# A change to a kernel

A Trainium2 kernel in raw Bass. Each change is traced through the code before it is run; then its result is given, and at the end why.

## The inputs

The reference program's inputs, by name, type and shape:

~~~text
x: float32 [4, 1024, 256]
ctx_768: float32 [4, 64, 192]
L0_xattn_Wq1: float32 [256, 1024]
L0_xattn_Wk1: float32 [256, 1024]
L0_xattn_Wv1: float32 [256, 1024]
L0_xattn_Wo1: float32 [1024, 256]
L0_xattn_bo1: float32 [256]
L0_xattn_Wq2: float32 [256, 1024]
L0_xattn_Wk2: float32 [192, 1024]
L0_xattn_Wv2: float32 [192, 1024]
L0_xattn_Wo2: float32 [1024, 256]
L0_xattn_bo2: float32 [256]
L0_xattn_Wp: float32 [256, 2048]
L0_xattn_bp: float32 [2048]
L0_xattn_W2: float32 [1024, 256]
L0_xattn_b2: float32 [256]
L0_xattn_g1: float32 [256]
L0_xattn_be1: float32 [256]
L0_xattn_g2: float32 [256]
L0_xattn_be2: float32 [256]
L0_xattn_g3: float32 [256]
L0_xattn_be3: float32 [256]
~~~

## The kernel

This version passes the check below. Parts that the changes do not touch are left out, as marked.

~~~python
from collections import namedtuple
from contextlib import ExitStack
import concourse.bass as bass
from concourse import mybir
from concourse.alu_op_type import AluOpType as ALU
F32 = mybir.dt.float32
F32R = mybir.dt.float32r
ACT = mybir.ActivationFunctionType
AX = mybir.AxisListType
PART = 128
# ... lines 11 to 23 stand in the diff
"""
Semaphores = namedtuple("Semaphores", SEMAPHORES.split())
class Waits:
    def __init__(self, engine):
        self.engine, self.seen = engine, {}
    def wait_ge(self, semaphore, value):
        if self.seen.get(semaphore.name, 0) < value:
            self.engine.wait_ge(semaphore, value)
            self.seen[semaphore.name] = value
def numbered(keys):
    return {key: i + 1 for i, key in enumerate(keys)}
def block_kernel(nc, x, ctx, Wq1, Wk1, Wv1, Wo1, bo1, Wq2, Wk2, Wv2, Wo2, bo2, Wp, bp, W2, b2,
                 g1, be1, g2, be2, g3, be3, out):
    B, N, DIM = x.shape
    M, CD = ctx.shape[1:]
    INNER = Wq1.shape[1]
    DH = 64
    HEADS = INNER // DH
# ... lines 42 to 45 left out
    KT = DIM // PART
    PAIRS = HEADS // 2
    TILES = N // PART
    CHUNKS = N // BANK
    TPC = BANK // PART
    FT = FF // PART
    CREST = CD - PART
    NCH = B * CHUNKS
    GROUPS_B = PAIRS // 4
    GROUPS = B * GROUPS_B
    BC = PAIRS * CHUNKS
    NC = B * BC
    PRING = PAIRS + 1
    ARING = 3
    NT = B * TILES
    ROUNDS = NC * TILES
# ... lines 62 to 64 left out
    with stack:
# ... lines 66 to 75 left out
        cols = sb("cols", [PART, 6, KT])
# ... lines 77 to 79 left out
        hT = sb("hT", [PART, 2, KT, N], F32R)
# ... lines 81 to 86 left out
        rs1 = sb("rs1", [PART, TILES])
# ... lines 88 to 94 left out
        (oT, pT, vT, acc, qk1, sums, qk0, shift, maxima, raw_qk, wqk, raw_v, wv, wo1) = overlay(
# ... lines 96 to 104 left out
            ("raw_qk", [2, KT, PART], F32),
            ("wqk", [2, 2, 2, KT, PART], F32R),
            ("raw_v", [KT, BANK], F32),
            ("wv", [2, KT, BANK], F32R),
            ("wo1", [PAIRS, DIM], F32))
        qk = (qk0, qk1)
        (wkv2, wq2, wq2T, _, keys2, kv2, wo2, ctx_sb, ctxT) = overlay(
            ("wkv2", [2, 2, INNER], F32),
            ("wq2", [KT, INNER], F32),
            ("wq2T", [PAIRS, DIM], F32),
            ("oT_last", [N], F32),
            ("keys2", [B, KT, INNER], F32),
            ("kv2", [2, PAIRS, B * M], F32),
            ("wo2", [PAIRS, DIM], F32),
            ("ctx_sb", [2, CD], F32),
            ("ctxT", [2, B, M], F32))
        (values2,) = overlay(("values2", [B // 2, PAIRS, 2, DIM], F32))
        QF = 2 * FF // 4
        (wp0, wp1, wp2, wp3, _, crossB, valuesB_lo, turned_lo0, turned_lo1, w2, _, turned_lo2, _, valuesA, valuesA_lo, _,
         crossA, probs0, probs1, probs2, nmax2, lsum2, rsum2, _, turned0, turned1, turned2, valuesB) = overlay(
            *((f"wp{q}", [2, KT, 2, QF // 2], F32R) for q in range(4)),
            ("oT_rest", [N], F32),
            ("crossB", [2, KT, INNER], F32R),
# ... lines 128 to 136 left out
            ("crossA", [2, KT, INNER], F32R),
# ... lines 138 to 143 left out
        (wp0_in, wp1_in, wp2_in, wp3_in, _, w2_in) = overlay(
            *((f"wp{q}_in", [2, KT, 2, QF // 2], F32) for q in range(4)), ("before_w2", [9 * N], F32),
# ... lines 146 to 164 left out
        banks = {"S0a": SC[0][:, 0:BANK], "S0b": SC[0][:, BANK:], "S1a": SC[1][:, 0:BANK],
                 "S1b": SC[1][:, BANK:], "T0": FS[:, 0:BANK], "T1": FS[:, BANK:], "PV": PX[:, 0:BANK], "PJ": PX[:, BANK:]}
        keys2_dram = nc.dram_tensor("keys2_all", (PART, B, KT * INNER), F32, kind="Internal").ap()
        values2_dram = nc.dram_tensor("values2_all", (PART, B // 2, PAIRS, 2, DIM), F32, kind="Internal").ap()
        x1_dram = nc.dram_tensor("x_middle1", (B - 1, PART, TILES, DIM), F32, kind="Internal").ap()
# ... lines 170 to 176 stand in the diff
        ORDER = [0, B - 1, *range(1, B - 1)]
        FORDER = [(i + NCH // 2) % NCH for i in range(NCH)]
        TURNS = [(norm, i) for norm in (1, 2, 3) for i in range(NCH)]
# ... lines 180 to 188 stand in the diff
               [(2, TILES * (b - 1) + t) for t in range(TILES) if b] + [(1, TILES * (b + 1) + t) for t in range(TILES)]]
            + [(2, TILES * (B - 2) + t) for t in range(TILES)]
            + [key for i in range(NT + 3) for key in
               [(3, i - 3)] * (i >= 3) + [(2, TILES * (B - 1) + i)] * (i < TILES)])
        root_of = numbered([(1, b) for b in range(B)] + [(2, 0), (2, B - 1), (2, B), (3, 0), (3, 1)])
        root2 = {cc: root_of[(2, 0) if ORDER[cc // CHUNKS] < B - 1 else (2, B - 1 + cc % CHUNKS)] for cc in range(NCH)}
        bias_of = numbered([(1, t) for t in range(NT)] + [(2, i) for i in range(NT)])
        qk_of = numbered((P, u) for P in range(B * PAIRS) for u in (0, 2, 1, 3))
        def rows_there(key):
            return ((s.ln_rows_a, TPC * rows_of_a[key]) if key in rows_of_a
                    else (s.ln_rows, TPC * rows_of_v[key]))
        def turned_by(key, k=KT - 1):
            return KT * turn_of[key] + k + 1
        def xf_loads(n):
            return n // 4 + (1 if n % 4 < CHUNKS else 0) - (1 if n >= NCH else 0)
        def summed_by(C):
            return C // 2 + 1 if C < NC - 2 else NC // 2 + C - (NC - 2)
        def weights_of(P):
# ... lines 207 to 214 stand in the diff
        def next_part(C, n):
            return C, n // CHUNKS, n % CHUNKS
        def passed(C, t, half, head):
            return 2 * TILES * C + 2 * (CHUNKS * t + half) + head + 1
        def next_norm(b, c):
            return (1, CHUNKS * (b + 1) + c) if b + 1 < B else (2, c)
        def slot(C):
            P, c = divmod(C, CHUNKS)
            (b, n), D = divmod(C, BC), C // (4 * CHUNKS)
            jobs = [("max", C + 1, "T1")] if C + 1 < NC else []
            between = []
            if n - BC + 4 in range(CHUNKS if b + 1 < B else 1):
                between += [("ln", next_norm(b, n - BC + 4), k) for k in range(KT)]
# ... lines 228 to 231 left out
            through = ("PV", "T0") if between and between[0][0] == "ln" else ("PV", "S0b", "S1a")
# ... lines 233 to 242 left out
        def _(e):
            need = Waits(e)
            free = dict.fromkeys(banks, ((s.const, 0),))
            def bank_free(*names):
                for name in names:
                    for semaphore, value in free[name]:
                        need.wait_ge(semaphore, value)
            def turn_half(key, k, bank):
                need.wait_ge(*rows_there(key))
                need.wait_ge(s.const, 2)
                bank_free(bank)
                for j in range(TPC):
                    last = e.transpose(banks[bank][:, j * PART:(j + 1) * PART],
                                       xn[:, j, k * PART:(k + 1) * PART], ident[:, :])
                last.then_inc(s.ln_turned, 1)
                free[bank] = ((s.hT_lo, turned_by(key, k)),)
            def turn_norm(key, through=("T0", "T1")):
                for k, bank in enumerate(through):
                    turn_half(key, k, bank)
            def normed(key):
                need.wait_ge(s.hT_hi, turned_by(key))
                need.wait_ge(s.hT_lo, turned_by(key))
            def context_turn():
                for a in range(2):
                    for k, rows_k in ((0, PART), (1, CREST)):
                        bank = f"T{k}"
                        need.wait_ge(s.ctx_loaded, 16)
# ... lines 270 to 272 left out
                                    ident[:, :]).then_inc(s.ctx_turned, 1)
                        free[bank] = ((s.ctx_copied, 2 * a + k + 1),)
            def context_product(n):
                i, p = divmod(n, PAIRS)
# ... lines 277 to 289 stand in the diff
                        bank = ("PV", "PJ")[h]
                        need.wait_ge(s.wq2_loaded, 16)
                        bank_free(bank)
                        for j in range(4):
                            p = 4 * h + j
                            last = e.transpose(banks[bank][:, j * PART:(j + 1) * PART],
                                               wq2[:, k, p * PART:(p + 1) * PART], ident[:, :])
                        last.then_inc(s.wq2_turned, 1)
# ... lines 298 to 304 stand in the diff
                        r = slice(head * DH, (head + 1) * DH)
                        last = e.matmul(banks[bank][:, k * B * M:(k + 1) * B * M], wq2T[r, p, k * PART:(k + 1) * PART],
                                        kv2[r, 0, p, :], start=True, stop=True)
                last.then_inc(s.keys2_product, 1)
                for semaphore, bank in zip((s.keys2_v, s.keys2_a), fold_banks(p)):
                    free[bank] = ((semaphore, p + 1),)
            def fold_values(n):
                half, b2 = divmod(n, B // 2)
                need.wait_ge(s.wo2_loaded, 16)
# ... lines 314 to 320 stand in the diff
                                        wo2[r, p, :], start=True, stop=True)
                last.then_inc(s.values2_product, 1)
                for semaphore, bank in zip((s.values2_v, s.values2_a), fold_banks(n + PAIRS)):
                    free[bank] = ((semaphore, n + 1),)
            def project_qk(P, u, bank="PJ"):
# ... lines 326 to 329 left out
                for i, (w, h) in enumerate(TERMS):
                    for k in range(KT):
                        last = e.matmul(banks[bank], wqk[:, P % 2, w, kind, k, :],
                                        hT[:, h, k, c * BANK:(c + 1) * BANK],
                                        start=(i == k == 0), stop=(i == 2 and k == KT - 1))
                last.then_inc(s.qk_projected, 1)
                free[bank] = ((s.split_lo, qk_of[P, u]),)
            def project_v(D, jt, bank="PJ"):
# ... lines 338 to 340 left out
                for i, (h, w) in enumerate(TERMS):
                    for k in range(KT):
                        last = e.matmul(banks[bank], hT[:, h, k, jt * PART:(jt + 1) * PART], wv[:, w, k, :],
                                        start=(i == k == 0), stop=(i == 2 and k == KT - 1))
                last.then_inc(s.v_projected, 1)
                free[bank] = ((s.v_copied, TILES * D + jt + 1),)
            def first_score(C, t, half, head):
# ... lines 348 to 352 left out
                q0, r = c * BANK + t * PART, slice(head * DH, (head + 1) * DH)
# ... lines 354 to 358 left out
                free[bank] = ((s.row_max, passed(C, t, half, head)),)
            def turn_max(C, bank):
                need.wait_ge(s.max_in, C + 1)
# ... lines 362 to 364 left out
                free[bank] = ((s.shift_in, C + 1),)
            def score(R, part, head):
                C, jt = R // TILES, R % TILES
                P, c = C // CHUNKS, C % CHUNKS
                bank, r = SC[R % 2][:, head * BANK:(head + 1) * BANK], slice(head * DH, (head + 1) * DH)
                if part < len(TERMS):
                    for u in (2 + c, jt // TPC):
                        need.wait_ge(s.split_hi, qk_of[P, u])
                        need.wait_ge(s.split_lo, qk_of[P, u])
                    if part == 0:
                        bank_free(f"S{R % 2}" + "ab"[head])
                    h, w = TERMS[part]
                    queries, keys = slice(c * BANK, (c + 1) * BANK), slice(jt * PART, (jt + 1) * PART)
                    e.matmul(bank, qk[P % 2][r, 2 + h, keys], qk[P % 2][r, w, queries], start=(part == 0), stop=False)
                else:
# ... lines 380 to 382 left out
                    free[f"S{R % 2}" + "ab"[head]] = ((s.exponential, R + 1),)
            def attend(R):
# ... lines 385 to 388 left out
                bank = "S0a" if C + 1 < NC else "PV"
# ... lines 390 to 396 left out
                if jt == TILES - 1:
                    free[bank] = ((s.oT_written, C + 1),)
            def sum_keys(C, bank="PJ"):
# ... lines 400 to 406 left out
                free[bank] = ((s.sum_copied, C + 1),)
            def sum_two(C, bank):
# ... lines 409 to 417 left out
                free[bank] = ((s.sum_copied, C + 2),)
            def out1(b, t, bank="PJ"):
# ... lines 420 to 426 left out
                free[bank] = ((s.x1_added, TILES * b + t + 1),)
            def whole_array(jobs):
                for job in jobs:
# ... lines 430 to 437 left out
                    else:
                        turn_half(*job[1:])
            def score2(i):
                j, half_n = i // TILES, i // TPC % 2
                for half in range(2):
                    bank = f"S{i % 2}" + "ab"[half]
                    normed((2, i // TPC))
                    need.wait_ge(s.keys2_hi, KT * (j + 1))
                    if j:
                        need.wait_ge(s.keys2_lo, KT * j)
                    else:
                        need.wait_ge(s.keys2_lo_v, KT)
                    bank_free(bank)
                    for n, (h, w) in enumerate(TERMS):
                        for k in range(KT):
                            last = e.matmul(banks[bank], hT[:, h, k, i % TILES * PART:(i % TILES + 1) * PART],
                                            keys_hl[j % 2][:, w, k, half * BANK:(half + 1) * BANK],
                                            start=(n == k == 0), stop=(n == 2 and k == KT - 1))
                    last.then_inc(s.scored2, 1)
                free[f"S{i % 2}a"] = ((s.exp2_first, i + 1),)
                free[f"S{i % 2}b"] = ((s.soft_sub, i + 1),)
            def turn2(i):
                for half in range(2):
# ... lines 461 to 468 left out
                    free[bank] = ((s.p2T_v, 2 * i + half + 1),)
            def out2(i):
# ... lines 471 to 483 left out
                free[bank] = ((s.x2_added, i + 1),)
            def ffn_up(c, f):
                i = c * FT + f
                q, o = f * 4 // FT, f % (FT // 4) * PART
                for which, bank in ((1, ("S0a", "S1a")[f % 2]), (0, ("S0b", "S1b")[f % 2])):
# ... lines 489 to 491 left out
                    for term, (w, h) in enumerate(TERMS):
                        for k in range(KT):
                            last = e.matmul(banks[bank], wp[q][:, w, k, which, o:o + PART],
                                            hT[:, h, k, (c % 2) * BANK:(c % 2 + 1) * BANK],
                                            start=(term == k == 0), stop=(term == 2 and k == KT - 1))
                    last.then_inc(s.up_product, 1)
                    free[bank] = ((s.gelu if which else s.gated, i + 1),)
            def ffn_down(c, j):
# ... lines 500 to 508 left out
                last.then_inc(s.down_product, 1)
                free[bank] = ((s.y_added, TPC * c + j + 1),)
            context_turn()
# ... lines 512 to 521 stand in the diff
                fold_values(n)
            for i in range(0, TILES, 2):
                for o in range(2):
                    for head in range(2):
# ... lines 526 to 528 left out
            turn_max(0, "T1")
            project_qk(1, 0, "S1a")
            project_qk(1, 2, "S1b")
            for C in range(NC):
                for jt in range(TILES):
                    for part in range(len(TERMS) + 1):
                        for head in range(2):
                            score(TILES * C + jt, part, head)
                    if C + 1 < NC:
                        for head in range(2):
                            first_score(*next_part(C + 1, jt), head)
                if C == NC - 1:
                    sum_keys(C - 1, "T0")
                elif C and C % 2 == 0:
                    sum_two(C - 2, "T0")
# ... lines 544 to 546 left out
            for i in range(NT + 3):
# ... lines 548 to 553 left out
                if i % TPC in (2, 3) and i // TPC + 1 < NCH:
                    turn_half((2, i // TPC + 1), i % TPC - 2, ("PJ", "PV")[i % 2])
# ... lines 556 to 559 left out
                if i == 1:
                    sum_keys(NC - 1, "T0")
                if i == NT:
                    turn_norm((3, 0), ("S0a", "S0b"))
            for c in range(NCH + 1):
                for f in range(FT):
                    if c < NCH:
                        ffn_up(c, f)
                    if f == 5 and c + 1 < NCH:
                        turn_norm((3, c + 1))
# ... lines 570 to 572 left out
        def _(e):
            need = Waits(e)
            def ln_stats(src, mv_of, key):
                n, slot = stat_of[key], key[1] % TILES
                need.wait_ge(s.ln_agg, n - TILES if n > TILES else 0)
                e.bn_stats(stats[:, slot, :], src).then_inc(s.ln_stats, 1)
                need.wait_ge(s.ln_stats, n)
                e.bn_aggr(mv_of, stats[:, slot, :]).then_inc(s.ln_agg, 1)
            def stats1(b, t):
                need.wait_ge(x_loaded[b % 2], 16 * (b // 2 + 1))
                ln_stats(xres[:, b % 2, t, :], mv1[:, t, :], (1, TILES * b + t))
            def ln_inverse(rs, root):
                need.wait_ge(s.ln_root, root_of[root])
                e.reciprocal(rs, sd[:, 0:rs.shape[-1]]).then_inc(s.ln_rstd, 1)
            def negate_means(mv, b):
                need.wait_ge(s.ln_turned, KT * CHUNKS * b)
                e.tensor_scalar(negmean[:, :], mv, -1.0, None, ALU.mult).then_inc(s.ln_negated, 1)
            def ln_rows(key, root, src, mv, rs, slots=range(TPC)):
                need.wait_ge(s.ln_rstd, root)
                need.wait_ge(s.ln_turned, KT * turn_of[key])
                for j in slots:
                    e.tensor_scalar(xn[:, j, :], src(j), mv[:, j, 0:1], rs[:, j:j + 1],
                                    ALU.subtract, ALU.mult).then_inc(s.ln_rows, 1)
            def norm1(i):
                t0 = i * TPC
                ln_rows((1, i), root_of[1, 0], lambda j: xres[:, 0, t0 + j, :], mv1[:, t0:t0 + TPC], rs1[:, t0:t0 + TPC])
            def norm2(i, slots):
                t0 = TILES * ORDER[i // CHUNKS] + TPC * (i % CHUNKS)
                need.wait_ge(xf_loaded[i % 4], 16 * xf_loads(i))
                ln_rows((2, i), root2[i], lambda j: xf[:, i % 4, j, :], mv2[:, t0:t0 + TPC], rs2[:, t0:t0 + TPC], slots)
            def norm3(i, slots=range(TPC)):
                t0 = TPC * FORDER[i]
                need.wait_ge(xf_loaded[i % 4], 16 * xf_loads(NCH + i))
                ln_rows((3, i), root_of[3, int(t0 >= NT - TILES)], lambda j: xf[:, i % 4, j, :], mv3[:, t0:t0 + TPC],
                        rs3[:, t0:t0 + TPC], slots)
            def turn_half(key, k, bank):
                hi, lo = (hT[:, w, k, key[1] % 2 * BANK:(key[1] % 2 + 1) * BANK] for w in range(2))
                need.wait_ge(s.hT_hi, turned_by(key, k))
                if (key, k) in full_v:
                    need.wait_ge(s.cols_loaded, 96)
                    which = key[0] - 1
                    e.tensor_scalar(banks[bank], banks[bank], cols[:, 2 * which, k:k + 1],
                                    cols[:, 2 * which + 1, k:k + 1], ALU.mult, ALU.add).then_inc(s.hT_full_v, 1)
                    need.wait_ge(s.hT_full_v, full_v[key, k])
                else:
                    need.wait_ge(s.hT_full, full_a[key, k])
                e.tensor_tensor(lo, banks[bank], hi.bitcast(F32), ALU.subtract).then_inc(s.hT_lo, 1)
            def turn_norm(key, through=("T0", "T1")):
                for k, bank in enumerate(through):
                    turn_half(key, k, bank)
            def context_turn():
                bpt = PART // M
                for a in range(2):
                    for k, rows_k in ((0, PART), (1, CREST)):
                        need.wait_ge(s.ctx_turned, 2 * a + k + 1)
# ... lines 628 to 638 stand in the diff
                e.tensor_scalar(keys2[:, :, :, p * PART:p * PART + DH],
                                banks[fold_banks(p)[0]].rearrange("p (k b m) -> p b k m", k=KT, b=B), SCALE, None, ALU.mult
                                ).then_inc(s.keys2_v, 1)
            def fold_values(n):
# ... lines 643 to 645 left out
                e.tensor_copy(values2[:, b2, 2 * half:2 * half + 2, 0, :],
                              banks[fold_banks(n + PAIRS)[0]].rearrange("p (o n) -> p o n", o=2)).then_inc(s.values2_v, 1)
            def split_qk(P, u, bank="PJ"):
                kind, c = (1 if u < 2 else 0), u % 2
                span = slice(c * BANK, (c + 1) * BANK)
                need.wait_ge(s.split_hi, qk_of[P, u])
                hi, lo = (qk[P % 2][:, 2 * kind + w, span] for w in range(2))
                e.scalar_tensor_tensor(lo, banks[bank], SCALE if kind == 0 else 1.0, hi.bitcast(F32),
                                       ALU.mult, ALU.subtract).then_inc(s.split_lo, 1)
            def row_max(C, t, half, head):
                need.wait_ge(first_scored[head], TILES * C + CHUNKS * t + half + 1)
                need.wait_ge(s.max_in, C)
                e.tensor_reduce(nmax[:, head, t, half:half + 1], banks[PASS_BANKS[head][half]], AX.X, ALU.max,
                                negate=True).then_inc(s.row_max, 1)
            def gather_max(C):
                need.wait_ge(s.row_max, passed(C, TPC - 1, CHUNKS - 1, 1))
                need.wait_ge(s.max_turned, C)
                need.wait_ge(s.const, 8)
                e.tensor_reduce(maxima[:, :].rearrange("p (h n) -> p h n", h=2)[:, :, 0:TPC], nmax[:, :, :, :], AX.X,
                                ALU.min).then_inc(s.max_in, 1)
# ... lines 666 to 672 left out
            def invert_sums(C, halves=(0, 1)):
                part = slice(halves[0] * BANK // 2, (halves[-1] + 1) * BANK // 2)
                need.wait_ge(s.sum_copied, C + 1)
                e.reciprocal(sums[:, C % 2, part], sums[:, C % 2, part]).then_inc(s.sum_inverse, len(halves))
            def out1(b, t, bank="PJ"):
# ... lines 678 to 682 left out
                ln_stats(xres[:, b % 2, t, :], mv2[:, TILES * b + t, :], (2, TILES * b + t))
            def whole_array(jobs):
                for job in jobs:
# ... lines 686 to 691 left out
                    elif job[0] == "ln":
                        turn_half(*job[1:])
            def split_keys(k, half):
                hi, lo = (keys_hl[0][:, w, k, half * BANK:(half + 1) * BANK] for w in range(2))
                need.wait_ge(s.keys2_hi, k + 1)
                last = e.tensor_tensor(lo, lo.bitcast(F32), hi.bitcast(F32), ALU.subtract)
                if half:
                    last.then_inc(s.keys2_lo_v, 1)
# ... lines 700 to 706 left out
            def exponential2(i):
# ... lines 708 to 715 left out
                if i % TPC in (2, 3) and i // TPC + 1 < NCH:
                    turn_half((2, i // TPC + 1), i % TPC - 2, ("PJ", "PV")[i % 2])
                need.wait_ge(s.soft_max, i + 1)
                need.wait_ge(s.turned2, 2 * (i - 2) if i >= 3 else 0)
                need.wait_ge(s.max_turned, NC)
                e.tensor_tensor(P3[:, HB:], s3[:, HB:], nm[:, HB:].unsqueeze(2).to_broadcast([PART, HB, M]), ALU.add
                                ).then_inc(s.soft_sub, 1)
            def turn2(i):
                need.wait_ge(s.attended, ROUNDS)
                need.wait_ge(s.summed, summed_by(NC - 1))
                need.wait_ge(s.out2_product, max(i - 2, 0))
                for half in range(2):
                    hi, lo = (part[:, 4 * half:4 * half + 4, :].rearrange("p j n -> p (j n)") for part in turned[i % 3])
                    need.wait_ge(s.p2T_a, 2 * i + half + 1)
                    e.tensor_tensor(lo, banks[f"T{half}"], hi.bitcast(F32), ALU.subtract).then_inc(s.p2T_v, 1)
            def out2(i):
# ... lines 732 to 737 left out
                ln_stats(rows_of, mv3[:, i, :], (3, i))
# ... lines 739 to 752 left out
                need.wait_ge(s.down_product, TPC * c + j + 1)
                need.wait_ge(s.bias3_added, c + 1)
                e.tensor_tensor(xf[:, c % 4, j, :], banks[("PV", "PJ")[j % 2]][:, 0:DIM], xf[:, c % 4, j, :],
                                ALU.add).then_inc(s.y_added, 1)
# ... lines 757 to 775 stand in the diff
                fold_values(n)
            for i in range(TILES):
                for head in range(2):
                    row_max(*next_part(0, i), head)
            gather_max(0)
            make_shift(0, "T1")
            split_qk(1, 0, "S1a")
            split_qk(1, 2, "S1b")
            for C in range(NC):
                b, n = divmod(C, BC)
                if C + 1 < NC:
                    for i in range(TILES):
                        for head in range(2):
# ... lines 789 to 800 stand in the diff
                if n == BC - 6:
                    if b + 1 < B:
                        ln_inverse(rs1[:, :], (1, b + 1))
                        negate_means(mv1[:, :, 0], b + 1)
                    else:
                        ln_inverse(rs2[:, 0:NT - TILES], (2, 0))
                        negate_means(mv2[:, TILES * ORDER[0]:TILES * (ORDER[0] + 1), 0], b + 1)
                if C == NC - 1:
                    split_keys(1, 1)
                    invert_sums(C - 1)
                whole_array(slot(C))
            for i in range(NT + 3):
# ... lines 813 to 824 left out
                if i in (1, 2):
                    invert_sums(NC - 1, (i - 1,))
                if i in (TPC + 1, 2 * TPC + 1):
                    c = i // TPC + 1
                    ln_inverse(rs2[:, NT - TILES + i - TPC - 1:NT - TILES + i - 1], (2, B - 3 + c))
# ... lines 830 to 832 left out
                if i == NT - 4:
                    ln_inverse(rs3[:, 0:NT - TILES], (3, 0))
                if i in (NT - 2, NT - 1):
                    norm3(0, (2 * (i - NT + 2), 2 * (i - NT + 2) + 1))
                if i == NT:
                    turn_norm((3, 0), ("S0a", "S0b"))
            ln_inverse(rs3[:, NT - TILES:], (3, 1))
            for c in range(NCH + 1):
                for f in range(FT):
# ... lines 842 to 845 left out
                    if f == 5 and c + 1 < NCH:
                        turn_norm((3, c + 1))
# ... lines 848 to 850 left out
        def _(e):
            need = Waits(e)
            def ln_root(var, root, stat):
                need.wait_ge(s.ln_agg, stat_of[stat])
                need.wait_ge(s.const, 3)
                need.wait_ge(s.ln_rstd, root_of[root] - 1)
                e.activation(sd[:, 0:var.shape[-1]], var, ACT.Sqrt, bias=eps[:, 0:1]).then_inc(s.ln_root, 1)
            def norm_rows(key, src, rs, t0):
                need.wait_ge(s.ln_negated, root_of[key[0], key[1] // CHUNKS] - 1 if key[0] == 1 else B)
                need.wait_ge(s.ln_rstd, root_of[key[0], key[1] // CHUNKS])
                need.wait_ge(s.ln_turned, KT * turn_of[key])
# ... lines 862 to 869 left out
            def norm1(i):
                b, t0 = i // CHUNKS, i % CHUNKS * TPC
                norm_rows((1, i), lambda j: xres[:, b % 2, t0 + j, :], rs1, t0)
# ... lines 873 to 891 left out
            def turn_half(key, k, bank):
                which, c = key[0] - 1, key[1] % 2
                g, b = cols[:, 2 * which, k:k + 1], cols[:, 2 * which + 1, k:k + 1]
                need.wait_ge(s.ln_turned, turned_by(key, k))
                need.wait_ge(s.cols_loaded, 96)
                hT_free(key)
                e.activation(hT[:, 0, k, c * BANK:(c + 1) * BANK], banks[bank], ACT.Identity, bias=b, scale=g
                             ).then_inc(s.hT_hi, 1)
                if (key, k) in full_a:
                    need.wait_ge(s.hT_hi, turned_by(key, k))
                    e.activation(banks[bank], banks[bank], ACT.Identity, bias=b, scale=g).then_inc(s.hT_full, 1)
            def turn_norm(key, through=("T0", "T1")):
# ... lines 904 to 912 stand in the diff
                        need.wait_ge(s.wq2_turned, 2 * k + h + 1)
                        e.copy(wq2T[:, 4 * h:4 * h + 4, k * PART:(k + 1) * PART],
                               banks[("PV", "PJ")[h]].rearrange("p (j n) -> p j n", j=4)).then_inc(s.wq2T_in, 1)
            def fold_keys(p):
                need.wait_ge(s.keys2_product, p + 1)
                need.wait_ge(s.ctx_product, 2 * PAIRS)
                e.activation(keys2[:, :, :, p * PART + DH:(p + 1) * PART],
                             banks[fold_banks(p)[1]].rearrange("p (k b m) -> p b k m", k=KT, b=B), ACT.Copy, scale=SCALE
                             ).then_inc(s.keys2_a, 1)
            def fold_values(n):
# ... lines 923 to 925 left out
                e.copy(values2[:, b2, 2 * half:2 * half + 2, 1, :],
# ... lines 927 to 934 left out
            def copy_v(D, jt, bank="PJ"):
# ... lines 936 to 940 left out
                e.copy(vT[:, v_slot(D, jt), :], banks[bank]).then_inc(s.v_copied, 1)
# ... lines 942 to 950 left out
            def write_oT(C):
# ... lines 952 to 957 left out
                e.copy(oT[:, P % PRING, c * BANK:(c + 1) * BANK], banks["S0a" if C + 1 < NC else "PV"]).then_inc(s.oT_written, 1)
            def copy_sums(C, bank="PJ"):
                need.wait_ge(s.summed, summed_by(C))
                need.wait_ge(s.oT_scaled, C - 1)
                e.copy(sums[:, C % 2, :], banks[bank]).then_inc(s.sum_copied, 1)
            def copy_two(C, bank):
                need.wait_ge(s.summed, summed_by(C))
                for o in range(2):
                    need.wait_ge(s.oT_scaled, max(C + o - 1, 0))
                    for r in range(4):
                        g = 2 * o + r // 2
                        last = e.copy(sums[r * DH // 2:(r + 1) * DH // 2, o, :],
                                      banks[bank][g * DH // 2:(g + 1) * DH // 2, :])
                    last.then_inc(s.sum_copied, 1)
            def whole_array(jobs):
                for job in jobs:
# ... lines 974 to 977 left out
                    elif job[0] == "ln":
                        turn_half(*job[1:])
            def split_keys(j, k):
                hi, lo = (keys_hl[j % 2][:, w, k, :] for w in range(2))
                need.wait_ge(s.keys2_loaded, 16 * (j + 1))
                e.copy(hi, lo.bitcast(F32)).then_inc(s.keys2_hi, 1)
            def split_values(j, half):
                hi, lo = (part[:, 4 * half:4 * half + 4, :] for part in values[j % 2])
# ... lines 986 to 988 left out
                e.copy(hi, lo.bitcast(F32)).then_inc(s.values2_hi, 1)
            def exponential2(i):
# ... lines 991 to 996 left out
                need.wait_ge(s.max_turned, NC)
# ... lines 998 to 1004 left out
            def turn2(i):
                need.wait_ge(s.out2_product, max(i - 2, 0))
                for half in range(2):
                    need.wait_ge(s.turned2, 2 * i + half + 1)
                    e.copy(turned[i % 3][0][:, 4 * half:4 * half + 4, :].rearrange("p j n -> p (j n)"),
                           banks[f"T{half}"]).then_inc(s.p2T_a, 1)
            def ffn_up(c, f):
# ... lines 1012 to 1020 left out
                e.copy(uT[c % 2][:, 0, f, :], u_full[:, i % 3, :]).then_inc(s.u_hi, 1)
            def fetch_table(function, n):
                need.wait_ge(s.const, 3)
                e.activation(fetched[:, n:n + 1], eps[:, 0:1], function)
            fetch_table(ACT.Sqrt, 0)
            for n in range(2 * PAIRS):
                context_product(n)
# ... lines 1028 to 1037 stand in the diff
                fold_values(n)
            for i in range(TILES):
                copy_v(0, i, ("S0a", "S0b", "S1a", "S1b")[i % 4])
                if i == 1:
# ... lines 1042 to 1044 left out
            for C in range(NC):
                b, n = divmod(C, BC)
                norm_chunk = norm1 if b + 1 < B else norm2
# ... lines 1048 to 1057 left out
                if C == NC - 2:
                    for k in range(KT):
                        split_keys(0, k)
                if C == NC - 1:
                    copy_sums(C - 1, "T0")
                elif C and C % 2 == 0:
                    copy_two(C - 2, "T0")
                write_oT(C)
                whole_array(slot(C))
            for i in range(NT + 3):
                if 0 <= i - 2 < NT:
                    turn2(i - 2)
                if i % TPC in (2, 3) and i // TPC + 1 < NCH:
                    turn_half((2, i // TPC + 1), i % TPC - 2, ("PJ", "PV")[i % 2])
                if i < NT:
                    exponential2(i)
                if i == 1:
                    copy_sums(NC - 1, "T0")
# ... lines 1076 to 1080 left out
                if i % TILES in (3, 4) and i // TILES + 1 < B:
                    split_keys(i // TILES + 1, i % TILES - 3)
                if i == NT - 4:
                    ln_root(mv3[:, 0:NT - TILES, 1], (3, 0), (3, NT - TILES - 1))
                if i == NT:
                    turn_norm((3, 0), ("S0a", "S0b"))
            ln_root(mv3[:, NT - TILES:, 1], (3, 1), (3, NT - 1))
            for c in range(NCH + 1):
                for f in range(FT):
                    if c < NCH:
                        ffn_up(c, f)
                    if f == 5 and c + 1 < NCH:
                        turn_norm((3, c + 1))
        @block.gpsimd
        def _(e):
# ... lines 1096 to 1100 left out
            def split_wqk(P):
                flat = "p i k n -> p (i k n)"
                need.wait_ge(s.wqk_loaded, 32 * (P + 1))
# ... lines 1104 to 1106 left out
            def split_wv(D):
                flat = "p k n -> p (k n)"
                need.wait_ge(s.wv_loaded, 16 * (D + 1))
# ... lines 1110 to 1139 left out
            def scale_oT(C):
                there = oT[:, C // CHUNKS % PRING, C % CHUNKS * BANK:(C % CHUNKS + 1) * BANK]
                need.wait_ge(s.sum_inverse, 2 * (C + 1))
                need.wait_ge(s.oT_written, C + 1)
                e.tensor_tensor(there, there, sums[:, C % 2, :], ALU.mult).then_inc(s.oT_scaled, 1)
            def scale2(i):
                P3 = probs[i % 3][:, :].rearrange("p (h m) -> p h m", h=HEADS)
                need.wait_ge(s.soft_inverse, i + 1)
                e.tensor_tensor(P3, P3, rsum2[:, i % 2, :].unsqueeze(2).to_broadcast([PART, HEADS, M]), ALU.mult
                                ).then_inc(s.scaled2, 1)
            def split_keys(j, k, half):
                hi, lo = (keys_hl[j % 2][:, w, k, half * BANK:(half + 1) * BANK] for w in range(2))
                need.wait_ge(s.keys2_hi, KT * j + k + 1)
                last = e.tensor_tensor(lo, lo.bitcast(F32), hi.bitcast(F32), ALU.subtract)
                if half:
                    last.then_inc(s.keys2_lo, 1)
            def split_values(j, half):
                hi, lo = (part[:, 4 * half:4 * half + 4, :] for part in values[j % 2])
                need.wait_ge(s.values2_hi, 2 * j + half + 1)
                e.tensor_tensor(lo, lo.bitcast(F32), hi.bitcast(F32), ALU.subtract).then_inc(s.values2_lo, 1)
            def split_ffn(n):
# ... lines 1161 to 1163 left out
                if n % 2:
                    part = slice(q * f4, (q + 1) * f4)
                    split_weights(w2_in[:, 1, part], w2[:, 0, part], w2[:, 1, part], s.ffn_split, n)
# ... lines 1167 to 1189 left out
            for C in range(NC):
# ... lines 1191 to 1199 left out
                for jt in range(1, TILES):
                    add_probs(TILES * C + jt)
                    if C == NC - 1 and jt in (2, 4):
                        scale_oT(C - 3 + jt // 2)
            for i in range(NT + 3):
                if i == 3:
                    scale_oT(NC - 1)
# ... lines 1207 to 1214 left out
                if i % TILES in (4, 5) and i // TILES + 1 < B:
                    split_keys(i // TILES + 1, i % TILES - 4, 0)
                    split_keys(i // TILES + 1, i % TILES - 4, 1)
# ... lines 1218 to 1222 left out
        def _(e):
# ... lines 1224 to 1226 left out
            def load_wqk(P):
                need.wait_ge(s.wqk_split, 2 * P)
                for i, w in enumerate((Wq1, Wk1)):
                    e.dma_start(raw_qk[:, i], w.rearrange("(k p) n -> p k n", p=PART)[:, :, weights_of(P)]
                                ).then_inc(s.wqk_loaded, 16)
            def load_wv(D):
                c = D % GROUPS_B * BANK
                need.wait_ge(s.wv_split, 2 * D)
                e.dma_start(raw_v[:, :, :], Wv1.rearrange("(k p) n -> p k n", p=PART)[:, :, c:c + BANK]
                            ).then_inc(s.wv_loaded, 16)
# ... lines 1237 to 1240 left out
            def load_values2(j):
# ... lines 1242 to 1244 left out
                for head in range(2):
                    e.dma_start(values[j % 2][1][head * DH:(head + 1) * DH, :, :].bitcast(F32),
                                values2_dram[half * M:(half + 1) * M, b2, :, head, :]).then_inc(s.values2_loaded, 16)
            def load_x1(i):
                b = ORDER[i // CHUNKS]
                need.wait_ge(s.x1_stored, 16 * (B - 1))
                e.dma_start(xf[:, i % 4], x1_dram[b, :, i % CHUNKS * TPC:(i % CHUNKS + 1) * TPC, :]
                            ).then_inc(xf_loaded[i % 4], 16)
# ... lines 1253 to 1260 stand in the diff
            load_wqk(0)
            for i, v in enumerate((g1, be1, g2, be2, g3, be3)):
                e.dma_start(cols[:, i, :], v.rearrange("(k p) -> p k", p=PART),
                            allow_slow_non_contiguous=True).then_inc(s.cols_loaded, 16)
            e.dma_start(wo2[:, :, :], Wo2.rearrange("(q p) n -> p q n", p=PART)).then_inc(s.wo2_loaded, 16)
# ... lines 1266 to 1274 left out
            need.wait_ge(s.keys2_v, PAIRS)
            e.dma_start(keys2_dram, keys2[:, :, :, :].rearrange("p b k n -> p b (k n)")).then_inc(s.keys2_stored, 16)
            need.wait_ge(s.values2_a, PAIRS // 2 * (B // 2))
            need.wait_ge(s.values2_v, PAIRS // 2 * (B // 2))
            e.dma_start(values2_dram, values2[:, :, :, :, :]).then_inc(s.values2_stored, 16)
            load_x(1)
            for P in range(B * PAIRS):
# ... lines 1282 to 1286 left out
                if P % PAIRS == 1 and b:
# ... lines 1288 to 1290 left out
                    need.wait_ge(s.ln_agg, stat_of[2, TILES * b - 1])
# ... lines 1292 to 1299 left out
            need.wait_ge(s.max_turned, NC)
            load_values2(0)
            need.wait_ge(s.attended, ROUNDS)
            need.wait_ge(s.probs_added, (TILES - 1) * NC)
# ... lines 1304 to 1312 left out
            for i in range(NCH // 2):
# ... lines 1314 to 1322 left out
                need.wait_ge(s.ln_agg, stat_of[3, TPC * (i + 1) - 1])
                load_x1(i + NCH // 2)
            for i in range(NCH):
                b, t0 = ORDER[FORDER[i] // CHUNKS], FORDER[i] % CHUNKS * TPC
                pieces = [slice(0, TPC)] if i + 1 < NCH else [slice(j, j + 1) for j in range(TPC)]
                for part in pieces:
                    need.wait_ge(s.y_added, TPC * i + part.stop)
                    e.dma_start(out[b, (t0 + part.start) * PART:(t0 + part.stop) * PART, :].rearrange(
                        "(t p) d -> p t d", p=PART), xf[:, i % 4, part]).then_inc(s.y_stored, 16)
# ... lines 1332 to 1357 left out
~~~

## The check

Each version is built for the chip and then run in the instruction-level simulator with its race detector on. The run must end, and the outputs must be finite and agree with the reference within bounds. A version can fail by a data race, a semaphore race, a deadlock, NaN or inf, wrong values, a read of memory that it has not written, or a refusal by the build. The simulator fills memory that was never written with NaN and refuses most reads of bytes that still belong to an earlier tile.

## Change 1, to the kernel above

~~~diff
--- before.py
+++ after.py
@@ -11,13 +11,13 @@
 BANK = 512
 EPS = 1e-5
 SEMAPHORES = """
-    x_loaded0 x_loaded1 cols_loaded ctx_loaded wkv2_loaded0 wkv2_loaded1 wqk_loaded wv_loaded wq2_loaded wo2_loaded
+    x_loaded0 x_loaded1 cols_loaded ctx_loaded wkv2_loaded0 wkv2_loaded1 wkv2_loaded2 wkv2_loaded3 wqk_loaded wv_loaded wq2_loaded wo2_loaded
     wo1_loaded rows_loaded bp_loaded keys2_stored values2_stored keys2_loaded values2_loaded wp_loaded w2_loaded
     xf_loaded0 xf_loaded1 xf_loaded2 xf_loaded3 x1_stored x2_stored y_stored
     const mask_made padded wqk_split wv_split ffn_split probs_added bias_added bias3_added scaled2 keys2_lo
     ctx_turned ctx_product wq2_turned keys2_product values2_product ln_turned qk_projected v_projected first_scored0 first_scored1
     max_turned scored attended summed out1_product scored2 turned2 out2_product up_product down_product
-    ctx_copied kv2_v keys2_v values2_v ln_stats ln_agg ln_rstd ln_rows ln_negated hT_full_v hT_lo split_lo row_max max_in
+    ctx_copied keys2_v values2_v ln_stats ln_agg ln_rstd ln_rows ln_negated hT_full_v hT_lo split_lo row_max max_in
     sum_inverse oT_scaled x1_added x2_added soft_max soft_sub soft_sum soft_inverse p2T_v gated u_lo y_added
     ln_root ln_centred ln_rows_a hT_hi hT_full kv2_a wq2T_in keys2_a values2_a split_hi v_copied shift_in exponential oT_written sum_copied
     keys2_hi keys2_lo_v exp2_first exp2 p2T_a gelu u_hi values2_hi values2_lo
@@ -170,7 +170,7 @@
         x2_dram = nc.dram_tensor("x_middle2", (NCH // 2, PART, TPC, DIM), F32, kind="Internal").ap()
         s = Semaphores(*(stack.enter_context(nc.semaphore(name)) for name in Semaphores._fields))
         x_loaded = (s.x_loaded0, s.x_loaded1)
-        wkv2_loaded = (s.wkv2_loaded0, s.wkv2_loaded1)
+        wkv2_loaded = (s.wkv2_loaded0, s.wkv2_loaded1, s.wkv2_loaded2, s.wkv2_loaded3)
         first_scored = (s.first_scored0, s.first_scored1)
         xf_loaded = (s.xf_loaded0, s.xf_loaded1, s.xf_loaded2, s.xf_loaded3)
         block = stack.enter_context(nc.Block())
@@ -180,9 +180,10 @@
         turn_of = {key: i for i, key in enumerate(TURNS)}
         ROWS_A = [(norm, i) for norm, i in TURNS if norm == 1 and i >= CHUNKS or norm == 2 and i < CHUNKS]
         rows_of_a, rows_of_v = numbered(ROWS_A), numbered(key for key in TURNS if key not in ROWS_A)
-        full_a = numbered((key, k) for key in TURNS for k in range(KT) if k == 0 and (key not in ROWS_A or key[1] % 2))
-        full_v = numbered((key, k) for key in TURNS for k in range(KT)
-                          if not (k == 0 and (key not in ROWS_A or key[1] % 2)))
+        def full_by_a(key, k):
+            return key[0] == 1 and key[1] < CHUNKS or k == 0 and (key not in ROWS_A or key[1] % 2)
+        full_a = numbered((key, k) for key in TURNS for k in range(KT) if full_by_a(key, k))
+        full_v = numbered((key, k) for key in TURNS for k in range(KT) if not full_by_a(key, k))
         stat_of = numbered(
             [(1, t) for t in range(TILES)]
             + [key for b in range(B - 1) for key in
@@ -207,8 +208,6 @@
             c = (P % PAIRS) * PART
             return slice(c, c + PART)
         CTX_BANKS = ("S0a", "S0b", "S1a", "S1b", "PV", "PJ")
-        def ctx_there(n):
-            return (s.kv2_a if n % 2 else s.kv2_v), n // 2 + 1
         def fold_banks(n):
             return CTX_BANKS[2 * n % 6], CTX_BANKS[2 * n % 6 + 1]
         PASS_BANKS = (("T0", "T1"), ("PV", "PJ"))
@@ -277,13 +276,13 @@
                 bank = CTX_BANKS[n % 6]
                 need.wait_ge(s.ctx_copied, 4)
                 need.wait_ge(s.padded, 2)
-                need.wait_ge(wkv2_loaded[i], 32)
+                need.wait_ge(wkv2_loaded[2 * i + 2 * p // PAIRS], 32)
                 bank_free(bank)
                 for k in range(2):
                     last = e.matmul(banks[bank][:, 0:B * M], wkv2[:, i, k, p * PART:(p + 1) * PART], ctxT[:, k, :, :],
                                     start=(k == 0), stop=(k == 1))
                 last.then_inc(s.ctx_product, 1)
-                free[bank] = (ctx_there(n),)
+                free[bank] = ((s.kv2_a, n + 1),)
             def turn_wq2():
                 for k in range(KT):
                     for h in range(PAIRS // 4):
@@ -298,7 +297,7 @@
                         free[bank] = ((s.wq2T_in, 2 * k + h + 1),)
             def fold_keys(p):
                 need.wait_ge(s.wq2T_in, 4)
-                need.wait_ge(*ctx_there(p))
+                need.wait_ge(s.kv2_a, p + 1)
                 bank_free(*fold_banks(p))
                 for k in range(KT):
                     for head, bank in enumerate(fold_banks(p)):
@@ -314,7 +313,7 @@
                 bank_free(*fold_banks(n + PAIRS))
                 for o in range(2):
                     p = 2 * half + o
-                    need.wait_ge(*ctx_there(PAIRS + p))
+                    need.wait_ge(s.kv2_a, PAIRS + p + 1)
                     for head, bank in enumerate(fold_banks(n + PAIRS)):
                         r = slice(head * DH, (head + 1) * DH)
                         last = e.matmul(banks[bank][:, o * DIM:(o + 1) * DIM], kv2[r, 1, p, b2 * PART:(b2 + 1) * PART],
@@ -512,10 +511,11 @@
             for n in range(2 * PAIRS):
                 context_product(n)
             turn_wq2()
-            for c in range(CHUNKS):
-                turn_norm((1, c))
-                for p in range(PAIRS // 2):
-                    fold_keys(PAIRS // 2 * c + p)
+            turn_norm((1, 0))
+            for p in range(PAIRS):
+                fold_keys(p)
+                if p == 2:
+                    turn_norm((1, 1))
             for u, bank in zip((0, 2, 1, 3), CTX_BANKS):
                 project_qk(0, u, bank)
             for n in range(PAIRS // 2 * (B // 2)):
@@ -628,11 +628,6 @@
                         e.tensor_copy(ctxT[0:rows_k, k, a * bpt:(a + 1) * bpt, :],
                                       banks[f"T{k}"][0:rows_k, 0:PART].rearrange("p (b m) -> p b m", b=bpt)
                                       ).then_inc(s.ctx_copied, 1)
-            def context_product(n):
-                if n % 2 == 0:
-                    need.wait_ge(s.ctx_product, n + 1)
-                    e.tensor_copy(kv2[:, n // PAIRS, n % PAIRS, :], banks[CTX_BANKS[n % 6]][:, 0:B * M]
-                                  ).then_inc(s.kv2_v, 1)
             def fold_keys(p):
                 need.wait_ge(s.keys2_product, p + 1)
                 need.wait_ge(s.ctx_product, 2 * PAIRS)
@@ -757,19 +752,16 @@
             e.memset(wkv2[CREST:PART, :, 1, :], 0.0).then_inc(s.padded, 1)
             e.memset(ctxT[CREST:PART, 1, :, :], 0.0).then_inc(s.padded, 1)
             context_turn()
-            for n in range(2 * PAIRS):
-                context_product(n)
-                if 2 <= n < 2 + TILES:
-                    stats1(0, n - 2)
-                if n == TILES + 3:
-                    ln_inverse(rs1[:, :], (1, 0))
-                    norm1(0)
-            for c in range(CHUNKS):
-                turn_norm((1, c))
-                if c == 0:
-                    norm1(1)
-                for p in range(PAIRS // 2):
-                    fold_keys(PAIRS // 2 * c + p)
+            for t in range(TILES):
+                stats1(0, t)
+            ln_inverse(rs1[:, :], (1, 0))
+            norm1(0)
+            norm1(1)
+            turn_norm((1, 0))
+            for p in range(PAIRS):
+                fold_keys(p)
+                if p in (2, 3):
+                    turn_half((1, 1), p - 2, ("T0", "T1")[p - 2])
             for u, bank in zip((0, 2, 1, 3), CTX_BANKS):
                 split_qk(0, u, bank)
             for n in range(PAIRS // 2 * (B // 2)):
@@ -789,12 +781,11 @@
                             row_max(*next_part(C + 1, i), head)
                     gather_max(C + 1)
                 if C == NC - 1:
+                    split_keys(0, 0)
                     split_keys(0, 1)
                     split_keys(1, 0)
                 if C >= 2:
                     invert_sums(C - 2)
-                if C == NC - 2:
-                    split_keys(0, 0)
                 if b + 1 < B and 5 <= n < 5 + TILES // 2:
                     stats1(b + 1, 2 * (n - 5))
                     stats1(b + 1, 2 * (n - 5) + 1)
@@ -904,9 +895,8 @@
                 for k, bank in enumerate(through):
                     turn_half(key, k, bank)
             def context_product(n):
-                if n % 2:
-                    need.wait_ge(s.ctx_product, n + 1)
-                    e.copy(kv2[:, n // PAIRS, n % PAIRS, :], banks[CTX_BANKS[n % 6]][:, 0:B * M]).then_inc(s.kv2_a, 1)
+                need.wait_ge(s.ctx_product, n + 1)
+                e.copy(kv2[:, n // PAIRS, n % PAIRS, :], banks[CTX_BANKS[n % 6]][:, 0:B * M]).then_inc(s.kv2_a, 1)
             def turn_wq2():
                 for k in range(KT):
                     for h in range(PAIRS // 4):
@@ -1028,10 +1018,11 @@
                 if n == TILES + 1:
                     ln_root(mv1[:, :, 1], (1, 0), (1, TILES - 1))
             turn_wq2()
-            for c in range(CHUNKS):
-                turn_norm((1, c))
-                for p in range(PAIRS // 2):
-                    fold_keys(PAIRS // 2 * c + p)
+            turn_norm((1, 0))
+            for p in range(PAIRS):
+                fold_keys(p)
+                if p in (2, 3):
+                    turn_half((1, 1), p - 2, ("T0", "T1")[p - 2])
             for u, bank in zip((0, 2, 1, 3), CTX_BANKS):
                 split_qk(0, u, bank)
             for n in range(PAIRS // 2 * (B // 2)):
@@ -1253,8 +1244,11 @@
             e.dma_start(ctx_sb[:, :, :], ctx.rearrange("b m c -> (b m) c").rearrange("(a p) c -> p a c", p=PART)
                         ).then_inc(s.ctx_loaded, 16)
             for i, w in enumerate((Wk2, Wv2)):
-                e.dma_start(wkv2[:, i, 0], w[0:PART]).then_inc(wkv2_loaded[i], 16)
-                e.dma_start(wkv2[0:CREST, i, 1], w[PART:CD]).then_inc(wkv2_loaded[i], 16)
+                for half in range(2):
+                    part = slice(half * INNER // 2, (half + 1) * INNER // 2)
+                    there = wkv2_loaded[2 * i + half]
+                    e.dma_start(wkv2[:, i, 0, part], w[0:PART, part]).then_inc(there, 16)
+                    e.dma_start(wkv2[0:CREST, i, 1, part], w[PART:CD, part]).then_inc(there, 16)
                 if i == 0:
                     load_x(0)
             e.dma_start(wq2[:, :, :], Wq2.rearrange("(k p) n -> p k n", p=PART)).then_inc(s.wq2_loaded, 16)
~~~

### Trace

1. Hunks in order.
- Names: `wkv2_loaded2/3` added, `kv2_v` removed; the tuple `wkv2_loaded` now has four entries.
- `full_a`/`full_v` are rebuilt from `full_by_a`: both halves of keys (1,0) and (1,1) go to ScalarE's table.
- `ctx_there` is removed. PE waits and `free[bank]` use `kv2_a` with n+1, p+1 and PAIRS+p+1.
- PE order: `turn_norm((1, 0))`, folds 0..2, `turn_norm((1, 1))`, folds 3..7.
- VectorE: `context_product` is gone. The stats, the inverse, `norm1(0)` and `norm1(1)` come before `turn_norm((1, 0))`; the (1,1) halves follow folds 2 and 3. `split_keys(0, 0)` moves from C = NC-2 to NC-1.
- ScalarE: it copies all of `kv2`; its turns are moved likewise.
- Sync: the `wkv2` loads are split into column halves.

2. Sizes. `PAIRS // 4` banks in `turn_wq2` and the two 512-wide halves of keys give INNER = 1024, PAIRS = 8. KT is 2. Two context blocks of 128 rows give B*M = 256, and 16 heads over 1024 score columns give M = 64, B = 4. `turned_by((1,1))` is 4, which fits CHUNKS = 2, TPC = 4 and TILES = 8.

3. Loads. Does each product wait for its own columns? Index `2 * i + 2 * p // PAIRS` parses as 2i + (2p)//8. For n=0, p=0 it is 0, columns 0..127 of half 0 (0..511). For p=3 it is 0, columns 384..511. For p=4 it is 1, columns 512..639. For n=15, i=1, p=7 it is 3. Each semaphore gets 2 x 16, and the wait is for 32, the full sum, so a partial count of one DMA cannot meet it. Rows CREST..127 of k=1 come from the VectorE memset, covered by `need.wait_ge(s.padded, 2)`. The DMA writes only `0:CREST`, so memset and loads are disjoint. All four semaphores are waited for, at n = 0, 4, 8 and 12, so later reuse of `wkv2` behind PE progress also follows every load.

4. `kv2` counts. ScalarE runs n = 0..15, each with `need.wait_ge(s.ctx_product, n + 1)` and one increment, so `kv2_a` = n+1 means copy n is done. Bank reuse: n=6 takes S0a again and waits `kv2_a` 1; n=15 takes S1b, last used at n=9, and waits 10. `fold_keys(p)` reads `kv2[:, 0, p]`, which is n=p, count p+1. `fold_values` reads `kv2[:, 1, p]`, which is n = 8+p, count `PAIRS + p + 1`. Both agree. `turn_wq2` takes PV and PJ, last used by n = 10 and 11, and waits 11 and 12.

5. Could the ScalarE root stop this loop for ever? At `n == TILES + 1` = 9, `ln_root` waits `ln_agg` for eight stats. VectorE now issues these right after `context_turn()`, needing only `x_loaded` and its own counts. `ln_inverse` then waits `ln_root` 1, which ScalarE delivers at n=9. PE may stand at product 15 waiting for `kv2_a` 10, but nothing in the root chain needs PE beyond the context turns. The chain opens.

6. `norm1(1)` ahead of the turn on VectorE is the serious deadlock question. `ln_rows` waits `ln_turned >= KT * turn_of[(1,1)]` = 2, which protects `xn` from overwrite. PE's `turn_norm((1, 0))` must finish both halves without VectorE's later `turn_half`. It waits `ln_rows` 4 (from `norm1(0)`), `const`, and T0/T1 free. Those entries are `ctx_copied` 3 and 4, from `free[bank] = ((s.ctx_copied, 2 * a + k + 1),)`, both already passed. PE reaches that point after `turn_wq2`, which needs ScalarE copies and the `wq2` load. So `ln_turned` reaches 2 and `norm1(1)` runs. ScalarE's (1,0) turn needs no lo result from VectorE on its printed lines; `hT_free` is left out.

7. Interleave at folds 2 and 3. PE fold 0 uses S0a/S0b, last read at ScalarE copies 12 and 13 (counts 13, 14); fold 1 S1a/S1b (15, 16); fold 2 PV/PJ, behind `wq2T_in` 3 and 4. Then PE's (1,1) turn waits `ln_rows` 8, produced before VectorE's (1,0) turn, and `hT_lo` 1 for T0 and 2 for T1. VectorE supplies those from its (1,0) turn, before any fold. PE fold 3 reuses S0a/S0b and waits `keys2_v` and `keys2_a` 1; both consumers evacuate fold 0 before touching (1,1). ScalarE after fold 2 waits `ln_turned` 3, already issued by PE; VectorE then waits `hT_hi` 3. For half 1 they sit after fold 3, which needs `keys2_product` 4; PE's fold 3 comes after its own half 1 and needs only fold 0 evacuated. Fold 7 reuses S1a/S1b, last used by fold 4, and waits 5. No cycle.

8. PSUM and `hT_full`. The first four entries of `full_a` are (1,0)k0, k1, (1,1)k0, k1 with counts 1..4, the order ScalarE executes. ScalarE writes hi, waits its own `hT_hi`, rewrites the bank in place with Identity (fp32, legal) and increments. VectorE waits `hT_hi` and then `need.wait_ge(s.hT_full, full_a[key, k])` before reading. PE refills only after `hT_lo`. Accesses to one bank are therefore serial, as the Trainium skill's PSUM page requires by bank and quadrant. While ScalarE handles T0, PE may write T1, a different bank. Later entries are renumbered in both tables by the same enumeration, and both engines test the same tables; `hT_full_v` now starts at (1,2)-class keys with count 1 and its first real increment.

9. Waits lost with VectorE's `context_product`. It had waited `ctx_product` up to 15. The remaining early VectorE writes are stats, `mv1`, `rs1`, `xn` and the (1,0) lo of `hT`. `fold_keys` still has `need.wait_ge(s.ctx_product, 2 * PAIRS)` before writing `keys2`. `values2` may lie over `wkv2`, `wq2` and `wq2T`: 8192 elements against 4096 + 2048 + 2048. VectorE gets there after `keys2_product` 8, and PE's in-order completion puts every product, wq2 transpose and wq2T read before it. ScalarE's `wq2T` writes precede too, through `wq2T_in` 4. Is `cols` read early on VectorE? The `else` branch does not read it, and each `full_v` entry carries its own `cols_loaded` wait. `kv2_v` appears on no printed line after the change; the left-out lines cannot be read.

10. `split_keys(0, 0)` at NC-1. Arguments are (k, half); it waits `keys2_hi` 1, raised by ScalarE at C = NC-2. Half 0 carries no increment, and `split_keys(0, 1)` follows on VectorE with the increment; in-order completion covers the earlier write. `score2` waits `keys2_lo_v` 2, met after (1,1). It writes a quarter of `keys_hl[0][:, 1]` that no printed line touches between the two places. ScalarE's split does not depend on it.

11. Weighing. Semaphores rise by one net. No count disagrees and no cycle remains. The riskiest new access is the early `norm1(1)` write of `xn`, closed by `need.wait_ge(s.ln_turned, KT * turn_of[key])` together with PE's independence from `hT_lo` there. The residual risk lies in left-out lines such as aliased overlays. The forecast is a pass.

Verdict before the run: it passes the check (chance of passing: 90 in 100).

### Result

The version passed the check. It also gave the right result on a Trainium2 chip.

## Why change 1 passed

A near version failed with a semaphore race:

~~~text
SemaphoreRace: PE (I-63) waits for semaphore $104 wkv2_loaded0 >= 32, which can be met by SP (I-23874) (incremented it to 16), SP (I-23875) (incremented it to 32) and also by SP (I-23876) (incremented it to 48), SP (I-23877) (incremented it to 64): on hardware the wait may pass after either.
~~~

From that version to this one:

~~~diff
--- before.py
+++ after.py
@@ -12,5 +12,5 @@
 EPS = 1e-5
 SEMAPHORES = """
-    x_loaded0 x_loaded1 cols_loaded ctx_loaded wkv2_loaded0 wkv2_loaded1 wqk_loaded wv_loaded wq2_loaded wo2_loaded
+    x_loaded0 x_loaded1 cols_loaded ctx_loaded wkv2_loaded0 wkv2_loaded1 wkv2_loaded2 wkv2_loaded3 wqk_loaded wv_loaded wq2_loaded wo2_loaded
     wo1_loaded rows_loaded bp_loaded keys2_stored values2_stored keys2_loaded values2_loaded wp_loaded w2_loaded
     xf_loaded0 xf_loaded1 xf_loaded2 xf_loaded3 x1_stored x2_stored y_stored
@@ -171,5 +171,5 @@
         s = Semaphores(*(stack.enter_context(nc.semaphore(name)) for name in Semaphores._fields))
         x_loaded = (s.x_loaded0, s.x_loaded1)
-        wkv2_loaded = (s.wkv2_loaded0, s.wkv2_loaded1)
+        wkv2_loaded = (s.wkv2_loaded0, s.wkv2_loaded1, s.wkv2_loaded2, s.wkv2_loaded3)
         first_scored = (s.first_scored0, s.first_scored1)
         xf_loaded = (s.xf_loaded0, s.xf_loaded1, s.xf_loaded2, s.xf_loaded3)
@@ -277,5 +277,5 @@
                 need.wait_ge(s.ctx_copied, 4)
                 need.wait_ge(s.padded, 2)
-                need.wait_ge(wkv2_loaded[i], 32 if p < PAIRS // 2 else 64)
+                need.wait_ge(wkv2_loaded[2 * i + 2 * p // PAIRS], 32)
                 bank_free(bank)
                 for k in range(2):
@@ -1245,7 +1245,9 @@
                         ).then_inc(s.ctx_loaded, 16)
             for i, w in enumerate((Wk2, Wv2)):
-                for half in (slice(0, INNER // 2), slice(INNER // 2, INNER)):
-                    e.dma_start(wkv2[:, i, 0, half], w[0:PART, half]).then_inc(wkv2_loaded[i], 16)
-                    e.dma_start(wkv2[0:CREST, i, 1, half], w[PART:CD, half]).then_inc(wkv2_loaded[i], 16)
+                for half in range(2):
+                    part = slice(half * INNER // 2, (half + 1) * INNER // 2)
+                    there = wkv2_loaded[2 * i + half]
+                    e.dma_start(wkv2[:, i, 0, part], w[0:PART, part]).then_inc(there, 16)
+                    e.dma_start(wkv2[0:CREST, i, 1, part], w[PART:CD, part]).then_inc(there, 16)
                 if i == 0:
                     load_x(0)
~~~

The easiest place to break was the column-half loading of `wkv2`. In the near version four DMAs for `i` = 0 raised `wkv2_loaded0` to 64, and `context_product` waited for 32 while `p < PAIRS // 2`. The message says that PE (I-63) waiting for 32 can be met by SP (I-23874) and (I-23875), and also by (I-23876) and (I-23877). By the order of the lines, the last two are likely the second half's loads.

The deciding rule comes from the message and the DMA page alike. Each DMA's 16 is made up of separate completions that are not FIFO, so counts from a later DMA can fill a threshold meant for earlier ones. PE could then multiply columns of the first half that have not landed. The near version on a chip: not run.

Here `there = wkv2_loaded[2 * i + half]` gives each half its own semaphore with two DMAs, 32 in all. `need.wait_ge(wkv2_loaded[2 * i + 2 * p // PAIRS], 32)` asks for that full sum: `i` = 0 uses index 0 for `p` 0 to 3 and index 1 for 4 to 7. No partial mixture can reach it.

The reordered turns hold too. `norm1(1)` overwrites `xn` only after `ln_turned` 2, and PE reaches that count without VectorE's later `turn_half`.

The trace in hindsight. The forecast was right. Step 3 decided it: the index arithmetic, and the wait for the full 32 on a semaphore with two DMAs. Steps 6 and 7 closed the reordering.

Step 5 is false in "PE may stand at product 15 waiting for `kv2_a` 10": ScalarE issues `context_product(9)` before `ln_root` at n = 9, so `kv2_a` reaches 10 without the root. The first PE wait that copy 9 leaves unmet is in `turn_wq2`, for PV, at `kv2_a` 11. The same step is also false in "nothing in the root chain needs PE beyond the context turns": ScalarE reaches `ln_root` only after its copies 0 to 9, and each waits for `ctx_product` n + 1, so the chain needs PE's products 0 to 9. Those products need at most `kv2_a` 4 and nothing from the root, so the conclusion of no cycle stands.

Step 6 left `hT_free` open and step 11 the unseen overlays; the pass showed no fault there in the simulator, and the chip run gave the right result.

To carry over. When a load is split into pieces that are waited for separately, check that each wait asks for the full sum of every DMA on its semaphore, save those whose increments are ordered after the wait or after the increments that it counts; a threshold partway through the sum of DMAs in flight together can be met by the later ones.
